# A change to a kernel

A Trainium2 kernel in Tile for eight cores. Each change is traced through the code before it is run; then its result is given, and at the end why.

## The inputs

From the reference program:

~~~python
kernel_name = 'mk_prb_d1_jaxref_r4_728603'
~~~

The reference program's inputs, by name, type and shape, before any split over the cores:

~~~text
L0_attn_x: bfloat16 [16, 1024, 256]
L0_attn_log_A: bfloat16 [256, 32]
L0_attn_B_w: bfloat16 [32, 256]
L0_attn_B_b: bfloat16 [32]
L0_attn_C_w: bfloat16 [32, 256]
L0_attn_C_b: bfloat16 [32]
L0_attn_D_skip: bfloat16 [256]
L0_attn_dt_w: bfloat16 [256, 256]
L0_attn_dt_b: bfloat16 [256]
L0_ffn_wg: bfloat16 [256, 8]
L0_ffn_w1: bfloat16 [8, 256, 1024]
L0_ffn_b1: bfloat16 [8, 1024]
L0_ffn_w2: bfloat16 [8, 1024, 256]
L0_ffn_b2: bfloat16 [8, 256]
~~~

## The kernel

This version passes the check below. Parts that the changes do not touch are left out, as marked.

~~~python
import numpy as np
import concourse.bass as bass
import concourse.tile as tile
from concourse import mybir
from concourse.kernels.custom_comms.mesh import tile_mesh_allgather_device
BF = mybir.dt.bfloat16
F32 = mybir.dt.float32
I32 = mybir.dt.int32
U32 = mybir.dt.uint32
ACTF = mybir.ActivationFunctionType
OP = mybir.AluOpType
AX = mybir.AxisListType
NCORE = 8
S = 1024
D = 256
NST = 32
E = 8
H = 1024
NT = 16
CAP = 4096
NSLOT_T = 39
NG = 4
GN = NST // NG
def input_shard_spec():
    return {"L0_attn_x": (("core_a", "core_b", "hbm"), None, None)}
def kernel(tc: tile.TileContext, ins: dict, outs: list) -> None:
    nc = tc.nc
    x = ins["L0_attn_x"]
    out = outs[0]
    groups = [list(range(NCORE))]
    eye = np.eye(128, dtype=np.float32)
    ident_d = nc.inline_tensor(eye, name="c_ident")
    upper_d = nc.inline_tensor(np.triu(np.ones((128, 128), np.float32), 1), name="c_upper")
    sel_d = nc.inline_tensor(
        np.kron(np.eye(8, dtype=np.float32), np.ones((1, 128), np.float32)), name="c_sel"
    )
    iota8_d = nc.inline_tensor(np.arange(8, dtype=np.float32)[None, :], name="c_iota8")
    iotaj_d = nc.inline_tensor(
        np.repeat(np.arange(40, dtype=np.float32), 8)[None, :], name="c_iotaj"
    )
    before_d = nc.inline_tensor(np.tril(np.ones((8, 8), np.float32), -1), name="c_before")
    from contextlib import ExitStack
    with ExitStack() as stk:
        cst = stk.enter_context(tc.tile_pool(name="cst", bufs=1))
        big = stk.enter_context(tc.tile_pool(name="big", bufs=1))
        tmp = stk.enter_context(tc.tile_pool(name="tmp", bufs=2))
        rep = stk.enter_context(tc.tile_pool(name="rep", bufs=GN + 2))
        lop = stk.enter_context(tc.tile_pool(name="lop", bufs=3))
        ysp = stk.enter_context(tc.tile_pool(name="ysp", bufs=2 * NG + 1))
        ffp = stk.enter_context(tc.tile_pool(name="ffp", bufs=2))
        dr = stk.enter_context(tc.tile_pool(name="dr", bufs=1, space=bass.MemoryType.DRAM))
        psU = stk.enter_context(tc.psum_pool(name="psU", bufs=2))
        psY = stk.enter_context(tc.psum_pool(name="psY", bufs=1))
        psM = stk.enter_context(tc.psum_pool(name="psM", bufs=2))
        def mtile(shape, dt=F32):
            return psM.tile(shape, dt, name="m", tag="m")
        nc.scalar.preload_act_table_set("natural_log_exp_and_others")
        x_sb = big.tile([128, NT, D], BF, name="x_sb")
        for s in range(2):
            for q in range(2):
                eng = nc.sync if q == 0 else nc.scalar
                lo = s * 8 + q * 4
                eng.dma_start(
                    out=x_sb[:, lo : lo + 4, :],
                    in_=x[s, q * 512 : (q + 1) * 512, :].rearrange("(i p) d -> p i d", p=128),
                )
        ident = cst.tile([128, 128], BF, name="ident")
        nc.gpsimd.dma_start(out=ident[:], in_=ident_d[:, :])
        upper = cst.tile([128, 128], BF, name="upper")
        nc.gpsimd.dma_start(out=upper[:], in_=upper_d[:, :])
        sel = cst.tile([128, 1024], BF, name="sel")
        nc.vector.memset(sel[:], 0.0)
        nc.gpsimd.dma_start(out=sel[0:8, :], in_=sel_d[:, :])
        iota8 = cst.tile([128, 8], F32, name="iota8")
        nc.sync.dma_start(out=iota8[:], in_=iota8_d[0:1, :].partition_broadcast(128).rearrange("p o e -> p (o e)"))
        iotaj = cst.tile([1, 40, 8], F32, name="iotaj")
        nc.sync.dma_start(out=iotaj[:], in_=iotaj_d[0:1, :].rearrange("o (j e) -> o j e", e=8))
        pid = nc.sync.partition_id()
        before = cst.tile([128, 8], F32, name="before")
        nc.sync.dma_start(
            out=before[:],
            in_=before_d[bass.ds(pid, 1), :].partition_broadcast(128).rearrange("p o e -> p (o e)"),
        )
        ones = cst.tile([128, 128], BF, name="ones")
        nc.vector.memset(ones[:], 1.0)
        dtw = tmp.tile([128, 2, D], BF, name="dtw", bufs=1)
        nc.scalar.dma_start(out=dtw[:], in_=ins["L0_attn_dt_w"][:, :].rearrange("(k p) d -> p k d", p=128))
        bcw = tmp.tile([64, D], BF, name="bcw", bufs=1)
        nc.scalar.dma_start(out=bcw[0:32, :], in_=ins["L0_attn_B_w"][:, :])
        nc.scalar.dma_start(out=bcw[32:64, :], in_=ins["L0_attn_C_w"][:, :])
        wg = cst.tile([128, 2, E], BF, name="wg")
        nc.sync.dma_start(out=wg[:], in_=ins["L0_ffn_wg"][:, :].rearrange("(k p) e -> p k e", p=128))
        dtb = cst.tile([128, 2], BF, name="dtb")
        nc.sync.dma_start(out=dtb[:], in_=ins["L0_attn_dt_b"][:].rearrange("(k p) -> p k", p=128))
        dsk = cst.tile([128, 2], BF, name="dsk")
        nc.sync.dma_start(out=dsk[:], in_=ins["L0_attn_D_skip"][:].rearrange("(k p) -> p k", p=128))
        cb = cst.tile([32, 1], BF, name="cb")
        nc.sync.dma_start(out=cb[:], in_=ins["L0_attn_C_b"][:].rearrange("(p o) -> p o", o=1))
        bb = cst.tile([128, NST], BF, name="bb")
        nc.sync.dma_start(
            out=bb[:],
            in_=ins["L0_attn_B_b"][:].rearrange("(o n) -> o n", o=1).partition_broadcast(128).rearrange("p o n -> p (o n)"),
        )
        logA = tmp.tile([128, 2, NST], BF, name="logA", bufs=1)
        nc.sync.dma_start(out=logA[:], in_=ins["L0_attn_log_A"][:, :].rearrange("(k p) n -> p k n", p=128))
        negA = cst.tile([128, 2, NST], F32, name="negA")
        nc.scalar.activation(negA[:], logA[:], ACTF.Exp)
        nc.vector.tensor_scalar(negA[:], negA[:], -1.0, None, OP.mult)
        dtb_f = cst.tile([128, 2], F32, name="dtb_f")
        nc.vector.tensor_copy(dtb_f[:], dtb[:])
        cb_f = cst.tile([32, 1], F32, name="cb_f")
        nc.vector.tensor_copy(cb_f[:], cb[:])
        eps = cst.tile([128, 1], F32, name="eps")
        nc.vector.memset(eps[:], 1e-5)
        wT = cst.tile([128, 2, D], BF, name="wT")
        bcT = cst.tile([128, 2, 64], BF, name="bcT")
        pt = mtile([128, 2, D], BF)
        for k in range(2):
            for m in range(2):
                nc.tensor.transpose(pt[:, k, m * 128 : (m + 1) * 128], dtw[:, m, k * 128 : (k + 1) * 128], ident[:])
        nc.scalar.copy(wT[:], pt[:])
        pt = mtile([128, 2, 64], BF)
        for k in range(2):
            nc.tensor.transpose(pt[:, k, :], bcw[:, k * 128 : (k + 1) * 128], ident[0:64, 0:64])
        nc.scalar.copy(bcT[:], pt[:])
        diagD = cst.tile([128, 2, 128], BF, name="diagD")
        dsk_f = cst.tile([128, 2], F32, name="dsk_f")
        nc.vector.tensor_copy(dsk_f[:], dsk[:])
        for k in range(2):
            nc.vector.tensor_scalar(diagD[:, k, :], ident[:], dsk_f[:, k : k + 1], None, OP.mult)
        mv = cst.tile([128, NT, 2], F32, name="mv")
        rstd = cst.tile([128, NT], F32, name="rstd")
        xn = big.tile([128, NT, D], BF, name="xn")
        xnT = big.tile([128, 2, NT * 128], BF, name="xnT")
        def stats(lo, hi):
            sts = []
            for i in range(lo, hi):
                st = tmp.tile([128, nc.vector.BN_STATS_DIM], F32, name="bnst", bufs=8)
                nc.vector.bn_stats(st[:], x_sb[:, i, :])
                sts.append(st)
            for i in range(lo, hi):
                nc.vector.bn_aggr(mv[:, i, :], sts[i - lo][:])
            lv = tmp.tile([128, 8], F32, name="lv")
            nc.scalar.activation(lv[:, 0 : hi - lo], mv[:, lo:hi, 1], ACTF.Ln, bias=eps[:])
            nc.scalar.activation(rstd[:, lo:hi], lv[:, 0 : hi - lo], ACTF.Exp, scale=-0.5)
        def normalise(lo, hi):
            for i in range(lo, hi):
                nc.vector.tensor_scalar(
                    xn[:, i, :], x_sb[:, i, :], mv[:, i, 0:1], rstd[:, i : i + 1], OP.subtract, OP.mult
                )
        def flip(dst, src, lo):
            p = mtile([128, 2, 512], BF)
            for k in range(2):
                for j in range(4):
                    nc.tensor.transpose(
                        p[:, k, j * 128 : (j + 1) * 128], src[:, lo + j, k * 128 : (k + 1) * 128], ident[:]
                    )
            nc.scalar.copy(dst[:, :, lo * 128 : (lo + 4) * 128], p[:])
        dt = big.tile([128, 2, NT * 128], F32, name="dt")
        wTok = big.tile([128, NT, D], BF, name="wTok")
        b_sb = big.tile([128, NT, NST], BF, name="b_sb")
        c_dram = [dr.tile([NST, S], BF, name="c_dram%d" % s) for s in range(2)]
        def proj_b(s, nb):
            pb = mtile([128, 4, NST])
            lo = s * 8 + nb * 4
            for j in range(4):
                for k in range(2):
                    nc.tensor.matmul(
                        pb[:, j, :],
                        lhsT=xnT[:, k, (lo + j) * 128 : (lo + j + 1) * 128],
                        rhs=bcT[:, k, 0:32],
                        start=k == 0,
                        stop=k == 1,
                    )
            nc.vector.tensor_tensor(
                b_sb[:, lo : lo + 4, :], pb[:], bb[:].unsqueeze(1).to_broadcast([128, 4, NST]), OP.add
            )
        def proj_c(s):
            c_sb = tmp.tile([32, 1024], BF, name="c_sb", bufs=1)
            for nb in range(2):
                pc = mtile([32, 512])
                for k in range(2):
                    nc.tensor.matmul(
                        pc[:],
                        lhsT=bcT[:, k, 32:64],
                        rhs=xnT[:, k, s * 1024 + nb * 512 : s * 1024 + (nb + 1) * 512],
                        start=k == 0,
                        stop=k == 1,
                    )
                nc.scalar.activation(
                    c_sb[:, nb * 512 : (nb + 1) * 512], pc[:], ACTF.Identity, bias=cb_f[:, 0:1]
                )
            nc.sync.dma_start(out=c_dram[s][:, :], in_=c_sb[:])
        def proj_dt(s, hf, nb):
            c0 = s * 1024 + nb * 512
            cols = slice(c0, c0 + 512)
            z = mtile([128, 512])
            for k in range(2):
                nc.tensor.matmul(
                    z[:], lhsT=wT[:, k, hf * 128 : (hf + 1) * 128], rhs=xnT[:, k, cols], start=k == 0, stop=k == 1
                )
            a = tmp.tile([128, 512], F32, name="sp_a")
            r = tmp.tile([128, 512], F32, name="sp_r")
            nc.scalar.activation(a[:], z[:], ACTF.Abs, bias=dtb_f[:, hf : hf + 1])
            if s == 0:
                nc.vector.tensor_scalar(r[:], z[:], dtb_f[:, hf : hf + 1], 0.0, OP.add, OP.max)
            else:
                nc.scalar.activation(r[:], z[:], ACTF.Relu, bias=dtb_f[:, hf : hf + 1])
            nc.scalar.activation(a[:], a[:], ACTF.Exp, scale=-1.0)
            nc.scalar.activation(a[:], a[:], ACTF.Ln, bias=1.0)
            eng = nc.vector if s == 0 else nc.gpsimd
            eng.tensor_tensor(dt[:, hf, cols], r[:], a[:], OP.add)
            w = tmp.tile([128, 512], BF, name="w")
            eng.tensor_tensor(w[:], dt[:, hf, cols], xnT[:, hf, cols], OP.mult)
            return w
        def proj_w(s, hf, nb, w):
            p = mtile([128, 4, 128], BF)
            for j in range(4):
                nc.tensor.transpose(p[:, j, :], w[:, j * 128 : (j + 1) * 128], ident[:])
            lo = s * 8 + nb * 4
            nc.scalar.copy(wTok[:, lo : lo + 4, hf * 128 : (hf + 1) * 128], p[:])
        y_parts = {}
        reps = {}
        cost = {"P": 0.0, "D": 0.0}
        def rep_load(s, n):
            nc.sync.dma_start(
                out=reps[s, n][0][:],
                in_=c_dram[s][n : n + 1, :].partition_broadcast(128).rearrange("p o t -> p (o t)"),
            )
        def rep_tiles(s, n, load=True):
            cr = rep.tile([128, 1024], BF, name="cr")
            dg = rep.tile([128, 8, 128], BF, name="dg")
            nc.gpsimd.affine_select(
                out=dg[:],
                in_=b_sb[:, s * 8 : (s + 1) * 8, n : n + 1].to_broadcast([128, 8, 128]),
                pattern=[[0, 8], [1, 128]],
                compare_op=OP.is_equal,
                fill=0.0,
                base=0,
                channel_multiplier=-1,
            )
            cost["P"] += 1.05
            reps[s, n] = cr, dg
            if load:
                rep_load(s, n)
        units = [
            (s, g, hf, g * GN + q)
            for s in range(2) for g in range(NG) for hf in range(2) for q in range(GN)
        ]
        NU = len(units)
        ab, uu, hh, hcs, ys_ps = {}, {}, {}, {}, {}
        def emit_a(i):
            s, g, hf, n = units[i]
            t = lop.tile([128, 1024], F32, name="ab", tag="abar", bufs=4)
            nc.scalar.activation(t[:], dt[:, hf, s * 1024 : (s + 1) * 1024], ACTF.Exp, scale=negA[:, hf, n : n + 1])
            ab[i] = t
        def emit_u(i):
            s, g, hf, n = units[i]
            u = psU.tile([128, 1024], F32, name="u", tag="u")
            dg = reps[s, n][1]
            for j in range(8):
                nc.tensor.matmul(
                    u[:, j * 128 : (j + 1) * 128],
                    lhsT=wTok[:, s * 8 + j, hf * 128 : (hf + 1) * 128],
                    rhs=dg[:, j, :],
                    start=True,
                    stop=True,
                )
            uu[i] = u
        def emit_s(i):
            h = lop.tile([128, 1024], BF, name="h", tag="h", bufs=4)
            nc.vector.tensor_tensor_scan(h[:], ab.pop(i)[:], uu.pop(i)[:], 0.0, OP.mult, OP.add)
            hh[i] = h
            cost["D"] += 2.19
        def emit_h(i, eng):
            s, g, hf, n = units[i]
            hc = lop.tile([128, 1024], BF, name="hc", tag="hc", bufs=4)
            eng.tensor_tensor(hc[:], hh.pop(i)[:], reps[s, n][0][:], OP.mult)
            hcs[i] = hc
        def emit_n(i):
            s, g, hf, n = units[i]
            q = n - g * GN
            if q == 0:
                ys_ps[0] = [psY.tile([128, 512], F32, name="y%d" % nb) for nb in range(2)]
            hc = hcs.pop(i)
            for nb in range(2):
                nc.tensor.matmul(
                    ys_ps[0][nb][:], lhsT=ident[:], rhs=hc[:, nb * 512 : (nb + 1) * 512],
                    start=q == 0, stop=q == GN - 1,
                )
            if q == GN - 1:
                ys = ysp.tile([128, 1024], BF, name="ys")
                for nb in range(2):
                    nc.scalar.copy(ys[:, nb * 512 : (nb + 1) * 512], ys_ps[0][nb][:])
                y_parts[s, hf, g] = ys
        gate = cst.tile([128, NT, 2], F32, name="gate")
        slot = cst.tile([128, NT, 2], I32, name="slot")
        te = cst.tile([1, 40], I32, name="te")
        xd = dr.tile([40 * 128, D], BF, name="xd")
        od = dr.tile([40 * 128, D], BF, name="od")
        R = {}
        sh = [128, NT, E]
        sh4 = [128, NT, 2, E]
        def r_tile(name, shape, dt_=F32):
            R[name] = tmp.tile(shape, dt_, name="r_" + name, bufs=1)
            return R[name]
        def router_0():
            zero = ffp.tile([128, 1024], BF, name="zero", tag="hT")
            nc.gpsimd.memset(zero[:], 0.0)
            nc.sync.dma_start(
                out=xd[:, :].rearrange("(a p b) d -> p a (b d)", p=128, b=4),
                in_=zero[:].unsqueeze(1).to_broadcast([128, 10, 1024]),
            )
            R["xT"] = big.tile([128, 2, NT * 128], BF, name="xT", tag="xT")
        def router_1():
# ... lines 316 to 335 left out
            cost["D"] += 0.9
        def router_2(lo):
            for j in range(lo, lo + 8):
                nc.vector.max(R["mx"][:, j, :], R["lg"][:, j, :])
            for j in range(lo, lo + 8):
                nc.vector.max_index(R["ix"][:, j, :], R["mx"][:, j, :], R["lg"][:, j, :])
            cost["D"] += 1.25
# ... lines 343 to 368 left out
        def router_4():
            tot, pre = R["tot"], R["pre"]
            cum = tot
            for lv, stp in enumerate((1, 2, 4, 8)):
                nx = tmp.tile([128, NT, 2 * E], F32, name="cum%d" % (lv % 2), tag="cum%d" % (lv % 2), bufs=1)
# ... lines 374 to 381 left out
            every = r_tile("every", [128, 8, 2 * E])
# ... lines 383 to 386 left out
        def router_5():
# ... lines 388 to 404 left out
            t2 = tmp.tile(sh4, F32, name="t2", tag="cum0", bufs=1)
# ... lines 406 to 417 left out
        scattered = []
        def scatter(j):
            for k in range(2):
                w = nc.gpsimd.indirect_dma_start(
                    out=xd[:, :],
                    out_offset=bass.IndirectOffsetOnAxis(ap=slot[:, j, k : k + 1].bitcast(U32), axis=0),
                    in_=xn[:, j, :],
                    in_offset=None,
                )
                tc.declare_no_dep(w.ins, group="scatter", reason="the slots of two scatters differ")
                tc.add_to_no_dep_group("scatter", w.ins)
                scattered.append(w)
            cost["P"] += 1.95
        def router_6():
# ... lines 432 to 446 left out
            nc.vector.tensor_tensor(gate[:, :, 0], den[:], loc[:, :, 0], OP.mult)
            nc.vector.tensor_tensor(ed[:], ed[:], den[:], OP.mult)
            nc.vector.tensor_tensor(gate[:, :, 1], ed[:], loc[:, :, 1], OP.mult)
            cost["D"] += 1.8
        w1, b1, w2, b2 = (ins["L0_ffn_" + k] for k in ("w1", "b1", "w2", "b2"))
        bias_t = [cst.tile([128, 128 + D], BF, name="bias%d" % k) for k in range(2)]
        for t in bias_t:
            nc.vector.memset(t[:], 0.0)
        row0 = cst.tile([128, 128], BF, name="row0")
        nc.vector.memset(row0[:], 0.0)
        nc.vector.memset(row0[0:1, :], 1.0)
        F = {}
        def ffn_load(j):
            ev = nc.sync.value_load(te[0:1, j : j + 1], min_val=0, max_val=7)
            w1s = ffp.tile([128, 2, H], BF, name="w1s")
            nc.sync.dma_start(out=w1s[:], in_=w1[bass.ds(ev, 1), :, :].rearrange("o (k p) h -> p (o k) h", p=128))
            w2s = ffp.tile([128, 8, D], BF, name="w2s")
            nc.sync.dma_start(out=w2s[:], in_=w2[bass.ds(ev, 1), :, :].rearrange("o (k p) d -> p (o k) d", p=128))
            bs = bias_t[j % 2]
            nc.sync.dma_start(out=bs[0:8, 0:128], in_=b1[bass.ds(ev, 1), :].rearrange("o (k p) -> (o k) p", p=128))
            nc.sync.dma_start(out=bs[0:1, 128:], in_=b2[bass.ds(ev, 1), :])
            xg = ffp.tile([128, D], BF, name="xg")
            rd = nc.sync.dma_start(out=xg[:], in_=xd[j * 128 : (j + 1) * 128, :])
            for w in scattered:
                tc.add_manual_dep(
                    rd.ins, w.ins.name,
                    mybir.DependencyInfo(mybir.DependencyClass.Sync, mybir.DependencyReason.DATA),
                    reason="rows of the slots",
                )
            F[j] = [w1s, w2s, bs, xg]
        def ffn_flip(j):
            xg = F[j][3]
            p = mtile([128, 2, 128], BF)
            for k in range(2):
                nc.tensor.transpose(p[:, k, :], xg[:, k * 128 : (k + 1) * 128], ident[:])
            xgT = ffp.tile([128, 2, 128], BF, name="xgT")
            nc.scalar.copy(xgT[:], p[:])
            hT = ffp.tile([128, 8, 128], BF, name="hT")
            F[j] += [xgT, hT]
        def ffn_up(j, q):
# ... lines 487 to 492 left out
            for c in range(4):
                for k in range(2):
                    nc.tensor.matmul(
# ... lines 496 to 498 left out
                        start=False,
                        stop=k == 1 and c == 3,
                        skip_group_check=True,
                    )
            nc.scalar.activation(hT[:, q * 4 : (q + 1) * 4, :], p[:], ACTF.Relu)
        def ffn_down(j):
            w1s, w2s, bs, xg, xgT, hT = F.pop(j)
            p = mtile([128, D])
            nc.tensor.matmul(p[:], lhsT=row0[:], rhs=bs[:, 128:], start=True, stop=False)
            for c in range(8):
                nc.tensor.matmul(p[:], lhsT=hT[:, c, :], rhs=w2s[:, c, :], start=False, stop=c == 7)
            o = ffp.tile([128, D], BF, name="o_sb")
            nc.scalar.copy(o[:], p[:])
            nc.sync.dma_start(out=od[j * 128 : (j + 1) * 128, :], in_=o[:])
        mine = [dr.tile([S, D], BF, name="mine%d" % s) for s in range(2)]
        every_out = [dr.tile([NCORE, S, D], BF, name="every_out%d" % s) for s in range(2)]
        of = {}
        gath = {}
        def gather(i):
            for k in range(2):
                go = ffp.tile([128, D], BF, name="go", bufs=6)
                nc.gpsimd.indirect_dma_start(
                    out=go[:],
                    out_offset=None,
                    in_=od[:, :],
                    in_offset=bass.IndirectOffsetOnAxis(ap=slot[:, i, k : k + 1].bitcast(U32), axis=0),
                )
                dgt = ffp.tile([128, 128], BF, name="dgt", bufs=6)
                nc.scalar.activation(dgt[:], ident[:], ACTF.Copy, scale=gate[:, i, k : k + 1])
                gath[i, k] = go, dgt
            cost["P"] += 1.95
        def stem(i):
            s, j = divmod(i, 8)
            if s not in of:
                if not of:
                    both = big.tile([128, 2, 8, D], BF, name="both", tag="xT")
                    of[0], of[1] = both[:, 0, :, :], both[:, 1, :, :]
            gs = range(NG) if s == 0 else range(NG - 1)
            p = mtile([128, D])
            nc.tensor.matmul(p[:], lhsT=ident[:], rhs=x_sb[:, i, :], start=True, stop=False, skip_group_check=True)
            for hf in range(2):
                nc.tensor.matmul(
                    p[:, hf * 128 : (hf + 1) * 128], lhsT=xnT[:, hf, i * 128 : (i + 1) * 128], rhs=diagD[:, hf, :],
                    start=False, stop=False, skip_group_check=True,
                )
            for hf in range(2):
                for g in gs:
                    nc.tensor.matmul(
                        p[:, hf * 128 : (hf + 1) * 128],
                        lhsT=y_parts[s, hf, g][:, j * 128 : (j + 1) * 128],
                        rhs=ident[:],
                        start=False, stop=hf == 1 and g == gs[-1], skip_group_check=True,
                    )
            nc.scalar.copy(of[s][:, j, :], p[:])
        def experts(i):
            s, j = divmod(i, 8)
            p = mtile([128, D])
            nc.tensor.matmul(p[:], lhsT=ident[:], rhs=of[s][:, j, :], start=True, stop=False, skip_group_check=True)
            for k in range(2):
                go, dgt = gath.pop((i, k))
                nc.tensor.matmul(p[:], lhsT=dgt[:], rhs=go[:], start=False, stop=k == 1, skip_group_check=True)
            nc.scalar.copy(of[s][:, j, :], p[:])
        def total_last(j, g):
            p = mtile([128, D])
            nc.tensor.matmul(p[:], lhsT=ident[:], rhs=of[1][:, j, :], start=True, stop=False, skip_group_check=True)
            for hf in range(2):
                nc.tensor.matmul(
                    p[:, hf * 128 : (hf + 1) * 128],
                    lhsT=y_parts[1, hf, g][:, j * 128 : (j + 1) * 128],
                    rhs=ident[:],
                    start=False, stop=hf == 1, skip_group_check=True,
                )
            nc.scalar.copy(of[1][:, j, :], p[:])
        def send(s):
            nc.sync.dma_start(out=mine[s][:, :].rearrange("(j p) d -> p j d", p=128), in_=of[s])
            tile_mesh_allgather_device(tc, every_out[s][:, :, :], mine[s][:, :], replica_groups=groups)
            nc.sync.dma_start(
                out=out[:, :, :].rearrange("(r s) t d -> s r t d", s=2)[s],
                in_=every_out[s][:, :, :],
            )
        ET = mybir.EngineType
        todo = {}
        def at(i, fn, *args):
            todo.setdefault(i, []).append((fn, args))
        R0 = 6
        F0 = 28
        ws = {}
        def dt0(nb):
            ws["h", nb] = proj_dt(0, 1, nb)
        def w0(nb):
            proj_w(0, 1, nb, ws.pop(("h", nb)))
        at(0, dt0, 0)
        at(1, w0, 0)
# ... lines 592 to 596 left out
        at(5, normalise, 12, 16)
        at(R0 + 1, flip, xnT, xn, 8)
        at(R0 + 2, flip, xnT, xn, 12)
        at(R0, router_0)
        for q in range(4):
            at(R0 + 1 + q, lambda q=q: flip(R["xT"], x_sb, q * 4))
        at(R0 + 5, router_1)
        at(R0 + 6, router_2, 0)
        at(R0 + 7, router_2, 8)
        at(R0 + 8, router_3)
        at(R0 + 9, router_4)
        at(R0 + 11, router_5)
        for j in range(NT):
            at(R0 + 12 + j // 2, scatter, j)
        at(R0 + 14, router_6)
        steps = R0 + 16
        for hf in range(2):
            for nb in range(2):
                def dt1(hf=hf, nb=nb):
                    ws[hf, nb] = proj_dt(1, hf, nb)
                    cost["P"] += 2.5
                at(steps, dt1)
                at(steps + 2, lambda hf=hf, nb=nb: proj_w(1, hf, nb, ws.pop((hf, nb))))
                steps += 4
        at(steps + 2, proj_b, 1, 0)
        at(steps + 3, proj_b, 1, 1)
        at(steps + 4, proj_c, 1)
        for j in range(NSLOT_T):
            f = F0 + 2 * j
            at(f - 2, ffn_load, j)
            at(f - 1, ffn_flip, j)
            at(f, ffn_up, j, 0)
            at(f, ffn_up, j, 1)
            at(f + 1, ffn_down, j)
        G0 = F0 + 2 * NSLOT_T + 2
        for j in range(NT):
            at(G0 + j, gather, j)
            at(67 + j if j < 8 else 114 + (j - 8) // 2, stem, j)
            at(G0 + j + 2, experts, j)
        at(G0 + 10, send, 0)
        with tc.manual_schedule(engines={ET.PE, ET.Activation, ET.DVE, ET.Pool}):
            stats(0, 4)
            normalise(0, 4)
            flip(xnT, xn, 0)
            stats(4, 8)
            w00 = proj_dt(0, 0, 0)
            normalise(4, 8)
            proj_b(0, 0)
            flip(xnT, xn, 4)
            proj_w(0, 0, 0, w00)
            w01 = proj_dt(0, 0, 1)
            proj_b(0, 1)
            proj_w(0, 0, 1, w01)
            for n in range(GN):
                rep_tiles(0, n, load=False)
            emit_a(0)
            emit_u(0)
            emit_a(1)
            proj_c(0)
            for n in range(GN):
                rep_load(0, n)
            emit_u(1)
            emit_a(2)
            cost["P"] = 4.0
            cost["D"] = 0.0
            late = []
            lag = []
            for i in range(NU):
                s, g, hf, n = units[i]
                emit_s(i)
                for fn in late:
                    fn()
                late = []
                if cost["P"] + 2.08 <= cost["D"] + 1.0:
                    emit_h(i, nc.gpsimd)
                    cost["P"] += 2.08
                else:
                    late.append(lambda i=i: emit_h(i, nc.vector))
                    cost["D"] += 0.61
                if i + 3 < NU:
                    emit_a(i + 3)
                if i >= 2:
                    emit_n(i - 2)
                if i + 2 < NU:
                    emit_u(i + 2)
                q = i % (2 * GN)
                nxt = i // (2 * GN) + 1
                if nxt < 2 * NG:
                    s2, g2 = divmod(nxt, NG)
                    if 5 <= q < 7:
                        rep_tiles(s2, g2 * GN + q - 5)
                    elif 9 <= q < 15:
                        rep_tiles(s2, g2 * GN + q - 7)
                for fn, args in todo.pop(i, []):
                    fn(*args)
            for fn in late:
# ... lines 693 to 695 left out
            for i in sorted(todo):
                for fn, args in todo[i]:
                    fn(*args)
            for j in range(8):
                total_last(j, NG - 1)
            send(1)
~~~

## The check

Each version is built for the chip and then run in the instruction-level simulator with its race detector on. The run must end, and the outputs must be finite and agree with the reference within bounds. A version can fail by a data race, a semaphore race, a deadlock, NaN or inf, wrong values, a read of memory that it has not written, or a refusal by the build. The simulator fills memory that was never written with NaN and refuses most reads of bytes that still belong to an earlier tile. Tile gives a tile its slot at its first write; tiles of one tag take their slots in the order in which the code first writes them, while other ready work may be reordered; a deadlock over slots is found when the kernel is built.

## Change 1, to the kernel above

~~~diff
--- before.py
+++ after.py
@@ -28,8 +28,6 @@
     x = ins["L0_attn_x"]
     out = outs[0]
     groups = [list(range(NCORE))]
-    eye = np.eye(128, dtype=np.float32)
-    ident_d = nc.inline_tensor(eye, name="c_ident")
     upper_d = nc.inline_tensor(np.triu(np.ones((128, 128), np.float32), 1), name="c_upper")
     sel_d = nc.inline_tensor(
         np.kron(np.eye(8, dtype=np.float32), np.ones((1, 128), np.float32)), name="c_sel"
@@ -64,8 +62,12 @@
                     out=x_sb[:, lo : lo + 4, :],
                     in_=x[s, q * 512 : (q + 1) * 512, :].rearrange("(i p) d -> p i d", p=128),
                 )
+        ones = cst.tile([128, 128], BF, name="ones")
+        nc.gpsimd.memset(ones[:], 1.0)
         ident = cst.tile([128, 128], BF, name="ident")
-        nc.gpsimd.dma_start(out=ident[:], in_=ident_d[:, :])
+        nc.gpsimd.affine_select(
+            out=ident[:], in_=ones[:], pattern=[[1, 128]], compare_op=OP.is_equal, fill=0.0, base=0, channel_multiplier=-1
+        )
         upper = cst.tile([128, 128], BF, name="upper")
         nc.gpsimd.dma_start(out=upper[:], in_=upper_d[:, :])
         sel = cst.tile([128, 1024], BF, name="sel")
@@ -81,8 +83,6 @@
             out=before[:],
             in_=before_d[bass.ds(pid, 1), :].partition_broadcast(128).rearrange("p o e -> p (o e)"),
         )
-        ones = cst.tile([128, 128], BF, name="ones")
-        nc.vector.memset(ones[:], 1.0)
         dtw = tmp.tile([128, 2, D], BF, name="dtw", bufs=1)
         nc.scalar.dma_start(out=dtw[:], in_=ins["L0_attn_dt_w"][:, :].rearrange("(k p) d -> p k d", p=128))
         bcw = tmp.tile([64, D], BF, name="bcw", bufs=1)
@@ -105,11 +105,11 @@
         nc.sync.dma_start(out=logA[:], in_=ins["L0_attn_log_A"][:, :].rearrange("(k p) n -> p k n", p=128))
         negA = cst.tile([128, 2, NST], F32, name="negA")
         nc.scalar.activation(negA[:], logA[:], ACTF.Exp)
-        nc.vector.tensor_scalar(negA[:], negA[:], -1.0, None, OP.mult)
+        nc.gpsimd.tensor_scalar(negA[:], negA[:], -1.0, None, OP.mult)
         dtb_f = cst.tile([128, 2], F32, name="dtb_f")
-        nc.vector.tensor_copy(dtb_f[:], dtb[:])
+        nc.gpsimd.tensor_copy(dtb_f[:], dtb[:])
         cb_f = cst.tile([32, 1], F32, name="cb_f")
-        nc.vector.tensor_copy(cb_f[:], cb[:])
+        nc.gpsimd.tensor_copy(cb_f[:], cb[:])
         eps = cst.tile([128, 1], F32, name="eps")
         nc.vector.memset(eps[:], 1e-5)
         wT = cst.tile([128, 2, D], BF, name="wT")
@@ -125,9 +125,9 @@
         nc.scalar.copy(bcT[:], pt[:])
         diagD = cst.tile([128, 2, 128], BF, name="diagD")
         dsk_f = cst.tile([128, 2], F32, name="dsk_f")
-        nc.vector.tensor_copy(dsk_f[:], dsk[:])
+        nc.gpsimd.tensor_copy(dsk_f[:], dsk[:])
         for k in range(2):
-            nc.vector.tensor_scalar(diagD[:, k, :], ident[:], dsk_f[:, k : k + 1], None, OP.mult)
+            nc.gpsimd.tensor_scalar(diagD[:, k, :], ident[:], dsk_f[:, k : k + 1], None, OP.mult)
         mv = cst.tile([128, NT, 2], F32, name="mv")
         rstd = cst.tile([128, NT], F32, name="rstd")
         xn = big.tile([128, NT, D], BF, name="xn")
@@ -191,9 +191,8 @@
                     c_sb[:, nb * 512 : (nb + 1) * 512], pc[:], ACTF.Identity, bias=cb_f[:, 0:1]
                 )
             nc.sync.dma_start(out=c_dram[s][:, :], in_=c_sb[:])
-        def proj_dt(s, hf, nb):
-            c0 = s * 1024 + nb * 512
-            cols = slice(c0, c0 + 512)
+        def dt_z(s, hf, nb, eng):
+            cols = slice(s * 1024 + nb * 512, s * 1024 + (nb + 1) * 512)
             z = mtile([128, 512])
             for k in range(2):
                 nc.tensor.matmul(
@@ -202,13 +201,15 @@
             a = tmp.tile([128, 512], F32, name="sp_a")
             r = tmp.tile([128, 512], F32, name="sp_r")
             nc.scalar.activation(a[:], z[:], ACTF.Abs, bias=dtb_f[:, hf : hf + 1])
-            if s == 0:
+            if eng is nc.vector:
                 nc.vector.tensor_scalar(r[:], z[:], dtb_f[:, hf : hf + 1], 0.0, OP.add, OP.max)
             else:
                 nc.scalar.activation(r[:], z[:], ACTF.Relu, bias=dtb_f[:, hf : hf + 1])
+            return a, r
+        def dt_f(s, hf, nb, eng, a, r):
+            cols = slice(s * 1024 + nb * 512, s * 1024 + (nb + 1) * 512)
             nc.scalar.activation(a[:], a[:], ACTF.Exp, scale=-1.0)
             nc.scalar.activation(a[:], a[:], ACTF.Ln, bias=1.0)
-            eng = nc.vector if s == 0 else nc.gpsimd
             eng.tensor_tensor(dt[:, hf, cols], r[:], a[:], OP.add)
             w = tmp.tile([128, 512], BF, name="w")
             eng.tensor_tensor(w[:], dt[:, hf, cols], xnT[:, hf, cols], OP.mult)
@@ -243,24 +244,34 @@
             reps[s, n] = cr, dg
             if load:
                 rep_load(s, n)
+        CUTS = ((0, 512), (512, 768), (768, 1024))
         units = [
-            (s, g, hf, g * GN + q)
+            (s, g, hf, g * GN + q, 0, 1024)
             for s in range(2) for g in range(NG) for hf in range(2) for q in range(GN)
-        ]
+        ][: -2 * GN]
+        NW = len(units)
+        ends = []
+        for lo, hi in CUTS:
+            units += [(1, NG - 1, hf, (NG - 1) * GN + q, lo, hi) for hf in range(2) for q in range(GN)]
+            ends.append(len(units) - 1)
         NU = len(units)
+        carry = cst.tile([128, 2 * GN], BF, name="carry")
+        y_last = {}
         ab, uu, hh, hcs, ys_ps = {}, {}, {}, {}, {}
         def emit_a(i):
-            s, g, hf, n = units[i]
+            s, g, hf, n, lo, hi = units[i]
             t = lop.tile([128, 1024], F32, name="ab", tag="abar", bufs=4)
-            nc.scalar.activation(t[:], dt[:, hf, s * 1024 : (s + 1) * 1024], ACTF.Exp, scale=negA[:, hf, n : n + 1])
+            nc.scalar.activation(
+                t[:, 0 : hi - lo], dt[:, hf, s * 1024 + lo : s * 1024 + hi], ACTF.Exp, scale=negA[:, hf, n : n + 1]
+            )
             ab[i] = t
         def emit_u(i):
-            s, g, hf, n = units[i]
+            s, g, hf, n, lo, hi = units[i]
             u = psU.tile([128, 1024], F32, name="u", tag="u")
             dg = reps[s, n][1]
-            for j in range(8):
+            for j in range(lo // 128, hi // 128):
                 nc.tensor.matmul(
-                    u[:, j * 128 : (j + 1) * 128],
+                    u[:, j * 128 - lo : (j + 1) * 128 - lo],
                     lhsT=wTok[:, s * 8 + j, hf * 128 : (hf + 1) * 128],
                     rhs=dg[:, j, :],
                     start=True,
@@ -268,31 +279,47 @@
                 )
             uu[i] = u
         def emit_s(i):
+            s, g, hf, n, lo, hi = units[i]
+            w = hi - lo
             h = lop.tile([128, 1024], BF, name="h", tag="h", bufs=4)
-            nc.vector.tensor_tensor_scan(h[:], ab.pop(i)[:], uu.pop(i)[:], 0.0, OP.mult, OP.add)
+            c = hf * GN + n % GN
+            nc.vector.tensor_tensor_scan(
+                h[:, 0:w], ab.pop(i)[:, 0:w], uu.pop(i)[:, 0:w],
+                0.0 if lo == 0 else carry[:, c : c + 1], OP.mult, OP.add,
+            )
+            if hi < 1024:
+                nc.vector.tensor_copy(carry[:, c : c + 1], h[:, w - 1 : w])
+                cost["D"] += 0.06
             hh[i] = h
-            cost["D"] += 2.19
+            cost["D"] += 0.06 + 2.133 * w / 1024
         def emit_h(i, eng):
-            s, g, hf, n = units[i]
+            s, g, hf, n, lo, hi = units[i]
+            w = hi - lo
             hc = lop.tile([128, 1024], BF, name="hc", tag="hc", bufs=4)
-            eng.tensor_tensor(hc[:], hh.pop(i)[:], reps[s, n][0][:], OP.mult)
+            eng.tensor_tensor(hc[:, 0:w], hh.pop(i)[:, 0:w], reps[s, n][0][:, lo:hi], OP.mult)
             hcs[i] = hc
         def emit_n(i):
-            s, g, hf, n = units[i]
+            s, g, hf, n, lo, hi = units[i]
             q = n - g * GN
+            w = hi - lo
+            blocks = [(b, min(b + 512, w)) for b in range(0, w, 512)]
             if q == 0:
-                ys_ps[0] = [psY.tile([128, 512], F32, name="y%d" % nb) for nb in range(2)]
+                ys_ps[0] = [psY.tile([128, 512], F32, name="y%d" % nb) for nb in range(len(blocks))]
             hc = hcs.pop(i)
-            for nb in range(2):
+            for nb, (b0, b1) in enumerate(blocks):
                 nc.tensor.matmul(
-                    ys_ps[0][nb][:], lhsT=ident[:], rhs=hc[:, nb * 512 : (nb + 1) * 512],
+                    ys_ps[0][nb][:, 0 : b1 - b0], lhsT=ident[:], rhs=hc[:, b0:b1],
                     start=q == 0, stop=q == GN - 1,
                 )
             if q == GN - 1:
                 ys = ysp.tile([128, 1024], BF, name="ys")
-                for nb in range(2):
-                    nc.scalar.copy(ys[:, nb * 512 : (nb + 1) * 512], ys_ps[0][nb][:])
-                y_parts[s, hf, g] = ys
+                for nb, (b0, b1) in enumerate(blocks):
+                    nc.scalar.copy(ys[:, b0:b1], ys_ps[0][nb][:, 0 : b1 - b0])
+                if w == 1024:
+                    y_parts[s, hf, g] = ys
+                else:
+                    for j in range(lo // 128, hi // 128):
+                        y_last[hf, j] = ys[:, j * 128 - lo : (j + 1) * 128 - lo]
         gate = cst.tile([128, NT, 2], F32, name="gate")
         slot = cst.tile([128, NT, 2], I32, name="slot")
         te = cst.tile([1, 40], I32, name="te")
@@ -458,10 +485,11 @@
         F = {}
         def ffn_load(j):
             ev = nc.sync.value_load(te[0:1, j : j + 1], min_val=0, max_val=7)
-            w1s = ffp.tile([128, 2, H], BF, name="w1s")
-            nc.sync.dma_start(out=w1s[:], in_=w1[bass.ds(ev, 1), :, :].rearrange("o (k p) h -> p (o k) h", p=128))
-            w2s = ffp.tile([128, 8, D], BF, name="w2s")
-            nc.sync.dma_start(out=w2s[:], in_=w2[bass.ds(ev, 1), :, :].rearrange("o (k p) d -> p (o k) d", p=128))
+            w12 = ffp.tile([128, 4096], BF, name="w12", tag="w12")
+            w1s = w12[:, 0:2048].rearrange("p (k h) -> p k h", k=2)
+            w2s = w12[:, 2048:4096].rearrange("p (k d) -> p k d", k=8)
+            nc.sync.dma_start(out=w1s, in_=w1[bass.ds(ev, 1), :, :].rearrange("o (k p) h -> p (o k) h", p=128))
+            nc.sync.dma_start(out=w2s, in_=w2[bass.ds(ev, 1), :, :].rearrange("o (k p) d -> p (o k) d", p=128))
             bs = bias_t[j % 2]
             nc.sync.dma_start(out=bs[0:8, 0:128], in_=b1[bass.ds(ev, 1), :].rearrange("o (k p) -> (o k) p", p=128))
             nc.sync.dma_start(out=bs[0:1, 128:], in_=b2[bass.ds(ev, 1), :])
@@ -527,15 +555,16 @@
                 nc.scalar.activation(dgt[:], ident[:], ACTF.Copy, scale=gate[:, i, k : k + 1])
                 gath[i, k] = go, dgt
             cost["P"] += 1.95
-        def stem(i):
+        def begin():
+            both = big.tile([128, 2, 8, D], BF, name="both", tag="xT")
+            of[0], of[1] = both[:, 0, :, :], both[:, 1, :, :]
+        def stem(i, more):
             s, j = divmod(i, 8)
-            if s not in of:
-                if not of:
-                    both = big.tile([128, 2, 8, D], BF, name="both", tag="xT")
-                    of[0], of[1] = both[:, 0, :, :], both[:, 1, :, :]
             gs = range(NG) if s == 0 else range(NG - 1)
             p = mtile([128, D])
             nc.tensor.matmul(p[:], lhsT=ident[:], rhs=x_sb[:, i, :], start=True, stop=False, skip_group_check=True)
+            if more:
+                nc.tensor.matmul(p[:], lhsT=ident[:], rhs=of[s][:, j, :], start=False, stop=False, skip_group_check=True)
             for hf in range(2):
                 nc.tensor.matmul(
                     p[:, hf * 128 : (hf + 1) * 128], lhsT=xnT[:, hf, i * 128 : (i + 1) * 128], rhs=diagD[:, hf, :],
@@ -550,41 +579,46 @@
                         start=False, stop=hf == 1 and g == gs[-1], skip_group_check=True,
                     )
             nc.scalar.copy(of[s][:, j, :], p[:])
-        def experts(i):
+        def experts(i, more):
             s, j = divmod(i, 8)
             p = mtile([128, D])
-            nc.tensor.matmul(p[:], lhsT=ident[:], rhs=of[s][:, j, :], start=True, stop=False, skip_group_check=True)
+            if more:
+                nc.tensor.matmul(p[:], lhsT=ident[:], rhs=of[s][:, j, :], start=True, stop=False, skip_group_check=True)
             for k in range(2):
                 go, dgt = gath.pop((i, k))
-                nc.tensor.matmul(p[:], lhsT=dgt[:], rhs=go[:], start=False, stop=k == 1, skip_group_check=True)
+                nc.tensor.matmul(
+                    p[:], lhsT=dgt[:], rhs=go[:], start=k == 0 and not more, stop=k == 1, skip_group_check=True
+                )
             nc.scalar.copy(of[s][:, j, :], p[:])
-        def total_last(j, g):
+        def total_last(j):
             p = mtile([128, D])
             nc.tensor.matmul(p[:], lhsT=ident[:], rhs=of[1][:, j, :], start=True, stop=False, skip_group_check=True)
             for hf in range(2):
                 nc.tensor.matmul(
                     p[:, hf * 128 : (hf + 1) * 128],
-                    lhsT=y_parts[1, hf, g][:, j * 128 : (j + 1) * 128],
+                    lhsT=y_last[hf, j],
                     rhs=ident[:],
                     start=False, stop=hf == 1, skip_group_check=True,
                 )
             nc.scalar.copy(of[1][:, j, :], p[:])
-        def send(s):
-            nc.sync.dma_start(out=mine[s][:, :].rearrange("(j p) d -> p j d", p=128), in_=of[s])
-            tile_mesh_allgather_device(tc, every_out[s][:, :, :], mine[s][:, :], replica_groups=groups)
-            nc.sync.dma_start(
-                out=out[:, :, :].rearrange("(r s) t d -> s r t d", s=2)[s],
-                in_=every_out[s][:, :, :],
-            )
+        def send(s, pr):
+            every = ffp.tile([128, NCORE, 2 * D], BF, name="every", tag="w12")
+            tile_mesh_allgather_device(
+                tc, every[:], of[s][:, 2 * pr : 2 * pr + 2, :].rearrange("p j d -> p (j d)"),
+                "R p f -> S p R f", replica_groups=groups,
+            )
+            o4 = out[:, :, :].rearrange("(r s) (j p) d -> s j p r d", s=2, p=128)
+            for q in range(2):
+                nc.sync.dma_start(out=o4[s, 2 * pr + q], in_=every[:, :, q * D : (q + 1) * D])
         ET = mybir.EngineType
         todo = {}
         def at(i, fn, *args):
             todo.setdefault(i, []).append((fn, args))
         R0 = 6
-        F0 = 28
+        F0 = R0 + 28
         ws = {}
         def dt0(nb):
-            ws["h", nb] = proj_dt(0, 1, nb)
+            ws["h", nb] = dt_f(0, 1, nb, nc.vector, *dt_z(0, 1, nb, nc.vector))
         def w0(nb):
             proj_w(0, 1, nb, ws.pop(("h", nb)))
         at(0, dt0, 0)
@@ -607,49 +641,61 @@
         at(R0 + 9, router_4)
         at(R0 + 11, router_5)
         for j in range(NT):
-            at(R0 + 12 + j // 2, scatter, j)
+            at(R0 + 12 + (j * 4) // 5, scatter, j)
         at(R0 + 14, router_6)
-        steps = R0 + 16
+        steps = F0 + 1
         for hf in range(2):
             for nb in range(2):
                 def dt1(hf=hf, nb=nb):
-                    ws[hf, nb] = proj_dt(1, hf, nb)
+                    ws[hf, nb] = dt_f(1, hf, nb, nc.gpsimd, *dt_z(1, hf, nb, nc.gpsimd))
                     cost["P"] += 2.5
                 at(steps, dt1)
-                at(steps + 2, lambda hf=hf, nb=nb: proj_w(1, hf, nb, ws.pop((hf, nb))))
+                at(steps + 4, lambda hf=hf, nb=nb: proj_w(1, hf, nb, ws.pop((hf, nb))))
                 steps += 4
         at(steps + 2, proj_b, 1, 0)
         at(steps + 3, proj_b, 1, 1)
         at(steps + 4, proj_c, 1)
         for j in range(NSLOT_T):
-            f = F0 + 2 * j
+            f = F0 + (3 * j) // 2
             at(f - 2, ffn_load, j)
             at(f - 1, ffn_flip, j)
             at(f, ffn_up, j, 0)
             at(f, ffn_up, j, 1)
             at(f + 1, ffn_down, j)
-        G0 = F0 + 2 * NSLOT_T + 2
+        G0 = F0 + (3 * NSLOT_T) // 2 + 3
+        at(66, begin)
+        for j in range(8):
+            at(67 + j, stem, j, False)
         for j in range(NT):
             at(G0 + j, gather, j)
-            at(67 + j if j < 8 else 114 + (j - 8) // 2, stem, j)
-            at(G0 + j + 2, experts, j)
-        at(G0 + 10, send, 0)
+            at(G0 + j + 3, experts, j, j < 8)
+        for pr in range(4):
+            at(G0 + 8 + 3 * pr, send, 0, pr)
+        for j in range(8):
+            at(115 + j, stem, 8 + j, True)
+        for (lo, hi), e in zip(CUTS, ends):
+            for j in range(lo // 128, hi // 128):
+                at(e + 3, total_last, j)
+            for pr in range(lo // 256, hi // 256):
+                at(e + 3, send, 1, pr)
         with tc.manual_schedule(engines={ET.PE, ET.Activation, ET.DVE, ET.Pool}):
+            V = nc.vector
             stats(0, 4)
             normalise(0, 4)
             flip(xnT, xn, 0)
             stats(4, 8)
-            w00 = proj_dt(0, 0, 0)
             normalise(4, 8)
+            w00 = dt_f(0, 0, 0, V, *dt_z(0, 0, 0, V))
+            flip(xnT, xn, 4)
             proj_b(0, 0)
-            flip(xnT, xn, 4)
             proj_w(0, 0, 0, w00)
-            w01 = proj_dt(0, 0, 1)
+            z01 = dt_z(0, 0, 1, V)
             proj_b(0, 1)
-            proj_w(0, 0, 1, w01)
+            w01 = dt_f(0, 0, 1, V, *z01)
             for n in range(GN):
                 rep_tiles(0, n, load=False)
             emit_a(0)
+            proj_w(0, 0, 1, w01)
             emit_u(0)
             emit_a(1)
             proj_c(0)
@@ -662,17 +708,17 @@
             late = []
             lag = []
             for i in range(NU):
-                s, g, hf, n = units[i]
+                w = (units[i][5] - units[i][4]) / 1024
                 emit_s(i)
                 for fn in late:
                     fn()
                 late = []
-                if cost["P"] + 2.08 <= cost["D"] + 1.0:
+                if cost["P"] + 2.08 * w <= cost["D"] + 1.0:
                     emit_h(i, nc.gpsimd)
-                    cost["P"] += 2.08
+                    cost["P"] += 0.07 + 2.01 * w
                 else:
                     late.append(lambda i=i: emit_h(i, nc.vector))
-                    cost["D"] += 0.61
+                    cost["D"] += 0.07 + 0.54 * w
                 if i + 3 < NU:
                     emit_a(i + 3)
                 if i >= 2:
@@ -696,6 +742,3 @@
             for i in sorted(todo):
                 for fn, args in todo[i]:
                     fn(*args)
-            for j in range(8):
-                total_last(j, NG - 1)
-            send(1)
~~~

### Trace

1. Diff, hunk by hunk.
- `ident`: DMA from DRAM becomes `affine_select` over `ones`; `ones` moves up to a GpSimd memset; `ident_d` goes.
- `negA`, `dtb_f`, `cb_f`, `dsk_f`, `diagD`: VectorE to GpSimd.
- `proj_dt` splits into `dt_z` and `dt_f` (tags `sp_a`, `sp_r`, `w`, psM `m`).
- `units` gains `lo, hi`; the last group is cut into 512/256/256 columns; new `carry`, `y_last`, `ends`; `emit_*` use widths.
- `ffn_load`: `w1s` and `w2s` become views of one `w12` tile.
- `begin` is split out of `stem`; `stem` and `experts` get `more`, `total_last` loses `g`; `send` gathers into SBUF tile `every`, tag `w12`.
- Times: `F0`, scatter, dt1, proj_b/proj_c for s=1, ffn, gather, stem, send.
- Prologue reordered; cost terms scaled; tail calls removed.

2. `ident`. The predicate value is `-p + j`, compared `is_equal` to 0, so ones survive on the diagonal and `fill=0.0` elsewhere. `ones` is memset just above on the same engine, through its own tile, so Tile orders it across the Q7 cores. All operands are SBUF, as GpSimd needs. The identity is right.

3. Constants on GpSimd. `negA` is read after the ScalarE Exp wrote it; `diagD` reads `ident` and `dsk_f`, both written above. None is in PSUM. Closed by the written order and Tile's tracked dependences.

4. Unit list. `GN = 32 // 4 = 8`, so the full list is 2·4·2·8 = 128, minus 16 gives `NW` = 112. Each cut adds 16: `ends` = 127, 143, 159 and `NU` = 160. For cut (512, 768), `emit_u` takes j = 4, 5 and writes u columns 0..255; the scan reads `[:, 0:256]`. Widths agree.

5. `carry`. c = hf·8 + n%8 covers 0..15. Cut 0 starts from 0.0 and copies its last h column; unit 128 reads column 0 written at unit 112. Is a bf16 `[P,1]` start value legal? The Trainium skill's page "VectorE: DVE Perf Modes" says a `[P, 1]` operand can be read at its own dtype. Whether the builder of the scan wants float32 is not printed. Rounding the state to bf16 at two places is small. No certain fault.

6. `emit_n`. For w = 512 or 256 `blocks` has one entry, so only `y0` is used; `b1` is local and does not alter the expert bias `b1`. ys tiles have 9 slots. s=0 uses 8, read by `stem` at 67..74; the tenth ys comes from unit 79 at i = 81. Later, cut 0's first ys comes at i = 121 while g 0..2 of s=1 still live: 6 + 1 = 7; its second comes at i = 129. Cut 1's first comes at i = 137, past the last `stem` at 122. Closed.

7. Gather buffers. `go` and `dgt` have 6 slots, two per gather. `G0 = 34 + 58 + 3 = 95`. At i = 98 both `experts(0)` and `gather(3)` run. Would four gathers need 8 slots? The registration loop puts `experts, 0` into the list for 98 at j = 0 and `gather, 3` at j = 3, so `experts(0)` is emitted first and frees two. Closed.

8. Experts and stems. `experts(8..15)` run at 106..113 with `more` False, so `start=k == 0` and nothing reads `of[1]` yet. `stem(8+j, True)` at 115..122 adds what they stored. y_parts of (1, hf, 2) is complete at i = 113. `send(0, pr)` at 103, 106, 109, 112 follows experts of its pair (at most 105). `total_last(0..3)` at 130 follows `emit_n(127)` at i = 129.

9. `w12`. 4096 bf16 is 8 KiB; `every` is 8·512 elements, also 8 KiB. The last `ffn_down` is at 92, before the first `every` at 103, so slots are free. The argument form of `tile_mesh_allgather_device` with SBUF operands is not printed; nothing is concluded from it.

10. Scatter and ffn. Scatter j=15 is at 6 + 12 + 12 = 30, `ffn_load(0)` at 32, so `scattered` is full when the manual dependences are made. The insides of the routers are partly left out; no verdict rests on them.

11. Projections for s=1. `steps = F0 + 1 = 35`; four rounds at 35, 39, 43, 47 leave `steps` = 51. Then `at(steps + 2, proj_b, 1, 0)` is at 53, `proj_b(1, 1)` at 54, `proj_c(1)` at 55. At 39 the list holds the first `proj_w` and then the second dt1, so tag `w` is fine. wTok of s=1 is ready at 51; `emit_u(64)` is emitted at i = 62. `emit_a(64)` at 61 reads dt written by 47. Both close.

12. Who reads `b_sb[:, 8:16, :]` and `c_dram[1]` first? At i = 53: q = 53 % 16 = 5, `nxt` = 53 // 16 + 1 = 4, `divmod(4, 4)` = (1, 0). The branch `if 5 <= q < 7:` calls `rep_tiles(1, 0)`. In the loop body that stands above `for fn, args in todo.pop(i, [])`, so it precedes `proj_b(1, 0)` of the same i. Its `affine_select` reads `b_sb[:, 8:16, 0:1]`, none of which any earlier line wrote; `proj_b(0, *)` wrote only tiles 0..7. Its `rep_load` reads `c_dram[1][0:1, :]`, while the only write, `proj_c(1)`, is at 55.

13. At i = 54, `rep_tiles(1, 1)` reads `b_sb` tiles 8..15 with only 8..11 written, and `c_dram[1]` still unwritten. The next `rep_tiles` comes at q = 9, i = 57, after 55, so just n = 0 and 1 of s=1 are hit.

14. Could Tile order the read after the later write? Dependences come from access history in written order, so the later write becomes a write-after-read, not a producer. GpSimd order is fixed by `manual_schedule`, and `proj_b` reaches `b_sb` after the select. For `c_dram[1]` the read precedes the tile's first write. Before the change `steps` started at 22, so proj_b was at 40, 41 and proj_c at 42, well ahead of 53; the constant moved 13 steps and crossed the consumer.

15. Weighing. Steps 12 and 13 are certain on every schedule: a read of a DRAM tile and SBUF region never written. The scan's bf16 start value and the collective's operand form are only possible faults. If the reads were let through, NaN from the unwritten bytes would flow through `dg` and `cr` into y, so E is the near alternative. The forecast is a failure by reading unwritten memory.

Verdict before the run: it reads memory that it has not written, or goes out of bounds (chance of passing: 4 in 100).

### Result

The version produced NaN or inf.

~~~text
concourse.bass_interp.WorkerFailure: Worker process crashed during simulation: 1 (exit code 1), 2 (exit code 1), 3 (exit code 1), 4 (exit code 1), 5 (exit code 1), 6 (exit code 1), 7 (exit code 1), 8 (exit code 1)
Worker 1 raised bass_rust.NonfiniteError: c_dram1_200 has 131072 nan elements, 100%
(The other workers' errors are in this exception's `raised`, and on stderr.)
~~~

## Trying a fix

Step 12 found this. The 131072 NaN elements of `c_dram1_200` are 128 partitions times 1024 columns: the broadcast `rep_load(1, 0)` issues at i = 53, before `proj_c(1)` at 55. A repair must place `proj_b` and `proj_c` of s=1 before 53, which also mends `b_sb`.

~~~diff
--- before.py
+++ after.py
@@ -653,7 +653,7 @@
                 at(steps + 4, lambda hf=hf, nb=nb: proj_w(1, hf, nb, ws.pop((hf, nb))))
                 steps += 4
-        at(steps + 2, proj_b, 1, 0)
-        at(steps + 3, proj_b, 1, 1)
-        at(steps + 4, proj_c, 1)
+        at(steps - 2, proj_b, 1, 0)
+        at(steps - 1, proj_b, 1, 1)
+        at(steps, proj_c, 1)
         for j in range(NSLOT_T):
             f = F0 + (3 * j) // 2
~~~

With `steps` at 51 the calls run at 49, 50 and 51, after both late flips of `xnT` at 7 and 8 and before `rep_tiles(1, 0)` at 53. Each `mtile` is still written and drained inside one call, and `c_sb` has no other use nearby, so no slot count grows. The remaining risk is a fault that the early stop hid: the bf16 `carry`, or the reuse of tag `w12` by `every` in the eight gathers. Chance of passing: 82 in 100.

The patched version passed the check.

The run confirms that with the calls at 49, 50 and 51 the check passes; the patched version was not run on a chip. The bf16 `carry` and the eight gathers into `every` pass as well. The patch cures the fault and adds no order beyond the producer's. It gives up no part of the change: the dt1 rounds stay at 35 to 47. A start of `steps` lower by 4 would give the same three steps (not run). Placing the projections before 53 is not the only repair: the first two `rep_tiles` calls of s=1 could instead be emitted after `proj_c(1)` at 55 and before `emit_u(64)` at 62 (not run).

## Why change 1 failed

Tile draws its dependences from the accesses in written order, so a write that the code writes later cannot feed a load written earlier. Before the change `steps` started at `R0 + 16`, which put the projections of the second sequence at 40 to 42, eleven steps clear of their first reader.

On a chip the reads would take whatever those bytes held, and states 0 and 1 of the second sequence would reach `out` wrong, so the code shows real harm.

The trace in hindsight. The forecast was right in cause; the run reports the unwritten read as NaN, the outcome that step 15 kept as "the near alternative". Step 12 decided the case by setting the loop's own call at i = 53 against the registered call at 55. Step 13 holds on the second early read and on the next one at 57, and step 14 on the earlier schedule. The patched version keeps the bf16 `carry` start value and the SBUF form of the collective, so the check accepts both doubts of steps 5 and 9.

To carry over. When a constant that schedules a producer is moved in a kernel emitted step by step, recompute the producer's last step and compare it with the first step that reads its buffers, including prefetches issued well before the units that use them.
